# A change to a kernel

A Trainium2 kernel in raw Bass. Each change is traced through the code before it is run; then its result is given, and at the end why.

## The inputs

The reference program's inputs, by name, type and shape:

~~~text
x: float32 [8, 1024, 128]
adj: float32 [1024, 1024]
L0_gnn_W1: float32 [256, 128]
L0_gnn_b1: float32 [256]
L0_gnn_g1: float32 [256]
L0_gnn_be1: float32 [256]
L0_gnn_W2: float32 [128, 256]
L0_gnn_b2: float32 [128]
L0_gnn_g2: float32 [128]
L0_gnn_be2: float32 [128]
L1_gnn_W: float32 [128, 128]
L1_gnn_b_lin: float32 [128]
L1_gnn_b: float32 [128]
L2_gnn_W1: float32 [128, 128]
L2_gnn_b1: float32 [128]
L2_gnn_W2: float32 [128, 128]
L2_gnn_b2: float32 [128]
L3_gnn_W: float32 [128, 128]
L3_gnn_a: float32 [256, 1]
~~~

## The kernel

This version passes the check below. Parts that the changes do not touch are left out, as marked.

~~~python
from contextlib import ExitStack, contextmanager
import concourse.bass as bass
from concourse import mybir
ALU = mybir.AluOpType
ACT = mybir.ActivationFunctionType
F32 = mybir.dt.float32
BF16 = mybir.dt.bfloat16
AX_X = mybir.AxisListType.X
P = 128
N = 1024
NT = N // P
RETIRED = []
@contextmanager
def semaphore(nc, name):
# ... lines 15 to 21 left out
def load_adjacency(nc, S, adj, tag="0"):
    with semaphore(nc, "adj_loaded" + tag) as adj_loaded, nc.Block() as block:
# ... lines 24 to 29 left out
def build_constants(nc, S):
    with semaphore(nc, "filled") as filled, semaphore(nc, "selected") as selected, nc.Block() as block:
# ... lines 32 to 41 left out
def clear_reflectors(nc, S):
    with semaphore(nc, "v_cleared") as v_cleared, nc.Block() as block:
# ... lines 44 to 47 left out
def build_laplacian(nc, S, gcn=False):
    A, L, ident = S["adj"], S["L"], S["ident"]
    with ExitStack() as ctx:
        tag = "g" if gcn else "l"
        sem = lambda n: ctx.enter_context(semaphore(nc, tag + n))
        turned = [ctx.enter_context(nc.psum_tensor(f"{tag}lap_turned{k}", [P, 2, 512], F32)) for k in range(2)]
        drow = ctx.enter_context(nc.psum_tensor(tag + "lap_drow", [P, 2, 512], F32))
        st = ctx.enter_context(nc.sbuf_tensor(tag + "lap_stat", [P, 12, NT], F32))
        junk = ctx.enter_context(nc.sbuf_tensor(tag + "lap_junk", [P, N], F32))
        dg = ctx.enter_context(nc.sbuf_tensor(tag + "lap_diag", [P, NT, P], F32))
        rows, cols, diag, deg, root, rinv, tmp, half, pos, dd = (st[:, i, :] for i in range(10))
        tr_done, tr_copied, summed, deg_ready, root_ready, dg_ready, row_ready = map(
            sem, ("lap_tr_done", "lap_tr_copied", "lap_summed", "lap_deg_ready", "lap_root_ready", "lap_dg_ready", "lap_row_ready"))
        chain = sem("lap_chain")
# ... lines 62 to 73 left out
                last = nc.tensor.matmul(drow[:, t // 4, (t % 4) * P:(t % 4) * P + P], S["ones"][:, :], dg[:, t, :],
                                        start=True, stop=True)
# ... lines 76 to 128 left out
NB_P = 32
PADC = 5 * NB_P + 16
XC = N + 5 * NB_P + 1
FILL = {6: 8, 5: 10, 4: 10, 3: 10}
def tridiagonalise(nc, S):
    A, V, ident, ones = S["L"], S["V"], S["ident"], S["ones"]
    dB, eB, hinv = S["dB"], S["eB"], S["hinv"]
    with ExitStack() as ctx:
        sem = lambda n: ctx.enter_context(semaphore(nc, "tri_" + n))
        sb = lambda n, s, d=F32: ctx.enter_context(nc.sbuf_tensor("tri_" + n, s, d))
# ... lines 139 to 142 left out
        rowsum = sb("rowsum", [P, NT]); corr = sb("corr", [P, NT]); t1 = sb("t1", [P, NT]); qa = sb("qa", [P, NT]); q = sb("q", [P, NT])
        zS = sb("zS", [P, NB_P, NT]); BnS = sb("BnS", [P, NB_P, NT]); part = sb("part", [P, 1]); kp = sb("kp", [P, 1]); mu = sb("mu", [P, 1]); tiny = sb("tiny", [P, 1])
        sg = sb("sg", [P, 1]); rt = sb("rt", [P, 1]); S2 = sb("S2", [P, 1]); one_half = sb("one_half", [P, 2]); fl = sb("fl", [P, NB_P]); s4 = sb("s4", [P, NB_P, 2])
        pair = sb("pair", [P, NB_P, 2]); inv = sb("inv", [P, 2])
        prodb = sb("prodb", [P, NT * 2 * NB_P]); prodc = sb("prodc", [P, NT * 2 * NB_P]); tr = sb("tr", [P, NT * 32])
        Cw = sb("Cw", [P, NT, NB_P]); Hw = sb("Hw", [P, NB_P, NT]); Mw = sb("Mw", [P, NB_P, NT]); hot2 = sb("hot2", [P, NB_P]); half_M = sb("half_M", [P, NB_P, NT])
        eS = sb("eS", [P, NB_P]); tauS = sb("tauS", [P, NB_P]); dS = sb("dS", [P, NB_P]); dq = sb("dq", [P, NB_P]); kS = sb("kS", [P, NB_P]); DS = sb("DS", [P, N])
        low = sb("low", [P, P]); half = sb("half", [P, P])
# ... lines 151 to 154 left out
        pivot = lambda s: pbank[:, 2 * s:2 * s + 2]
        kappa = lambda s: kbank[:, s:s + 1]
        sigma_v = kbank[:, NB_P:NB_P + 1]
        names = ("x_ready", "norm_part", "norm_ready", "pivot_ready", "root_ready", "rows_ready", "coefs_ready", "mv_ready", "xm_ready", "inv_ready", "s4_ready",
                 "sM_ready", "vm_ready", "v_ready", "w_ready", "kappa_part", "kappa_ready", "z_ready", "c_ready", "Bn_ready", "pool_step", "chain",
                 "fl_ready", "Cf_ready", "sum_ready", "gx_ready", "t_ready", "vmc_ready", "zh_ready", "norm_again")
        handles = tuple(sem(n) for n in names)
        (x_ready, norm_part, norm_ready, pivot_ready, root_ready, rows_ready, coefs_ready, mv_ready, xm_ready, inv_ready, s4_ready,
         sM_ready, vm_ready, v_ready, w_ready, kappa_part, kappa_ready, z_ready, c_ready, Bn_ready, pool_step, chain,
         fl_ready, Cf_ready, sum_ready, gx_ready, t_ready, vmc_ready, zh_ready, norm_again) = handles
# ... lines 165 to 172 stand in the diff
        last_body = len(bodies) - 1
        few = lambda T: T <= 2
        norm_first = lambda T: T <= 3
        idle = lambda T: FILL.get(T, 0)
        def chunks(b):
            T = NT - b
            return [(m, c0, min(512, T * P - c0)) for m in range(T) for c0 in range(0, T * P, 512)]
        per_chunks = [len(chunks(bd[0])) if k != last_body else 0 for k, bd in enumerate(bodies)]
        count = [bd[2] for bd in bodies]
        chunks_before = [sum(per_chunks[i] * count[i] for i in range(k)) for k in range(len(bodies))]
        panels_before = [sum(count[:k]) for k in range(len(bodies))]
        xcol = lambda b: A[:, b:NT, XC:XC + 1].rearrange("p t o -> p (t o)")
        vcol = lambda b, s: A[:, b:NT, N + s:N + s + 1].rearrange("p t o -> p (t o)")
        wcol = lambda b, s: A[:, b:NT, N + NB_P + s:N + 3 * NB_P + s + 1:2 * NB_P]
        v_w = lambda b: A[:, b:NT, N:N + 2 * NB_P].rearrange("p t (f s) -> p t f s", f=2)
        w_v = lambda t, s: A[:, t, N + NB_P:N + 3 * NB_P].rearrange("p (f s) -> p f s", f=2)[:, :, 0:s]
        @block.gpsimd
        def _(pool):
# ... lines 191 to 199 left out
            for k, (b, it0, cnt, s0, s1) in enumerate(bodies):
                T = NT - b
                for it in range(cnt):
                    pool.wait_ge(window_ready, it + (panels_before[k] + 1))
                    for s in range(s0, s1):
# ... lines 205 to 220 left out
                        else:
# ... lines 222 to 225 left out
                            pool.wait_ge(pool_step, 3 * r + 2)
                            nc.gpsimd.tensor_tensor(Bc[:, b:NT], nB[:, b:NT], half_M[:, s, 0:T], ALU.mult).then_inc(pool_step, 1)
                        pool.wait_ge(vm_ready, r + 1)
                        nc.gpsimd.tensor_tensor(A[:, b:NT, N + s:N + s + 4 * NB_P + 1:2 * NB_P], vm[:, b:NT].unsqueeze(2).broadcast_to([P, T, 3]),
                                                Hw[:, s, 0:T].unsqueeze(2).broadcast_to([P, T, 3]), ALU.add).then_inc(v_ready, 1)
        @block.tensor
        def _(pe):
            def four(out, lhsT, rhs, start=True, stop=True):
# ... lines 234 to 250 stand in the diff
                                                        start=(t == 0), stop=(t == T - 1))
                            if t == T - 1:
# ... lines 253 to 267 stand in the diff
                            if r:
                                pe.wait_ge(w_ready, r)
                            four(rows(s), hot, w_v(b, s)).then_inc(rows_ready, 1)
                            for t in range(T):
                                last = four(coefs(s), A[:, b + t, XC:XC + 1].broadcast_to([P, 32]), w_v(b + t, s), start=(t == 0), stop=(t == T - 1))
                            last.then_inc(coefs_ready, 1)
                        for t in range(first, T):
# ... lines 275 to 288 left out
                        else:
                            pe.wait_ge(kappa_part, r + 1)
                            four(kappa(s), half[:, 0:32], kp[:, :]).then_inc(kappa_ready, 1)
                            four(c_sum, half[:, 0:32], kp[:, :], stop=False)
                        pe.wait_ge(z_ready, r + 1)
                        four(c_sum, hot2[:, s:s + 1].broadcast_to([P, 32]), zS[:, s, 0:1], start=False).then_inc(c_ready, 1)
                    if k == last_body:
                        continue
                    pe.wait_ge(w_ready, s1 - s0)
                    for f in range(2):
                        for t in range(T):
# ... lines 300 to 305 stand in the diff
                            pe.wait_ge(updated, it * per_chunks[k] + (chunks_before[k] + i - 2))
                        g = slice(2 * NB_P * (i % 2), 2 * NB_P * (i % 2 + 1))
                        nc.tensor.matmul(ring[i % 4][:, 0:w], PTa[g, (b + m) * P:(b + m + 1) * P], PTb[g, b * P + c0:b * P + c0 + w],
                                         start=True, stop=True).then_inc(prod_ready, 1)
            S_ = bodies[last_body][4] - bodies[last_body][3]
            pe.wait_ge(w_ready, S_)
# ... lines 312 to 345 stand in the diff
                        act.wait_ge(xm_ready, r + 1)
                        nc.scalar.activation(vm[:, b:NT], xm[:, b:NT], ACT.Copy, scale=inv[:, 1:2]).then_inc(vm_ready, 1)
                        if few(T):
                            act.wait_ge(s4_ready, r + 1)
                            act.wait_ge(vm_ready, r + 1)
                            nc.scalar.activation(vmc[:, b:NT], vm[:, b:NT], ACT.Copy, scale=s4[:, s, 1:2]).then_inc(vmc_ready, 1)
# ... lines 352 to 370 stand in the diff
            dve.wait_ge(low_ready, 7)
            V_.memset(tiny[:, :], 1e-30).then_inc(start_ready, 1)
            V_.memset(one_half[:, 0:1], 1.0).then_inc(start_ready, 1)
            V_.memset(one_half[:, 1:2], 0.5).then_inc(start_ready, 1)
            V_.memset(DS[:, :], 0.0).then_inc(start_ready, 1)
            V_.memset(eB[:, :], 0.0).then_inc(start_ready, 1)
            V_.memset(hinv[:, :], 0.0).then_inc(saved, 1)
            dve.wait_ge(start_ready, 5)
            V_.tensor_copy(DS[:, 0:1], A[:, 0, 0:1]).then_inc(start_ready, 1)
            V_.tensor_scalar(xcol(0), A[:, :, 0:1].rearrange("p t o -> p (t o)"), 0.5, None, ALU.mult).then_inc(start_ready, 1)
# ... lines 381 to 408 stand in the diff
                        c3 = lambda a: a[:, b * 2 * NB_P:b * 2 * NB_P + T * 2 * s].rearrange("p (t f s) -> p t f s", f=2, s=s)
                        spread = lambda a: a.rearrange("p (f s) -> p f s", f=2).unsqueeze(1).broadcast_to([P, T, 2, s])
                        trc = tr[:, 0:T * 32].rearrange("p (t m) -> p t m", m=32)[:, :, 0]
                        tm = t1[:, act_t] if s else trc
# ... lines 413 to 442 stand in the diff
                                k_t = mark(ins)
                            else:
                                ins.then_inc(t_ready, 1)
                            dve.wait_ge(inv_ready, r + 1)
                            V_.scalar_tensor_tensor(out=gx[:, act_t], in0=X, scalar=inv[:, 0:1], in1=H_, op0=ALU.mult, op1=ALU.add).then_inc(gx_ready, 1)
                            if s:
                                after(k_t)
                                after(k_c)
                                V_.tensor_tensor(tm, trc, corr[:, act_t], ALU.add).then_inc(t_ready, 1)
                            dve.wait_ge(fl_ready, r + 1)
                            V_.scalar_tensor_tensor(out=s4[:, s, :], in0=one_half[:, :], scalar=inv[:, 0:1], in1=f1.broadcast_to([P, 2]), op0=ALU.mult, op1=ALU.mult).then_inc(s4_ready, 1)
                            dve.wait_ge(t_ready, r + 1)
                            kk = mark(V_.tensor_tensor(qa[:, act_t], tm, Mw[:, s, 0:T], ALU.mult))
# ... lines 456 to 464 left out
                            after(kk)
                            kk = mark(V_.scalar_tensor_tensor(out=q[:, act_t], in0=qa[:, act_t], scalar=c4h, in1=Bc[:, act_t], op0=ALU.mult, op1=ALU.add))
                            if s:
                                after(k_f)
                            V_.scalar_tensor_tensor(out=z, in0=tm, scalar=c4, in1=colf, op0=ALU.mult, op1=ALU.add).then_inc(z_ready, 1)
                            dve.wait_ge(kappa_ready, r + 1)
                            dve.wait_ge(vmc_ready, r + 1)
# ... lines 472 to 512 stand in the diff
                                after(k_c)
                                k_c = mark(V_.tensor_reduce(corr[:, act_t], c3(prodc), mybir.AxisListType.XY, ALU.add))
                            dve.wait_ge(inv_ready, r + 1)
                            if not s:
# ... lines 517 to 523 stand in the diff
                                after(k_t)
                            dve.wait_ge(s4_ready, r + 1)
                            V_.scalar_tensor_tensor(out=x3[:, act_t], in0=tm, scalar=c4, in1=gx[:, act_t], op0=ALU.mult, op1=ALU.mult,
                                                    accum_out=kp[:, 0:1]).then_inc(kappa_part, 1)
                            dve.wait_ge(sM_ready, r + 1)
                            kk = mark(V_.tensor_tensor(qa[:, act_t], tm, sM[:, act_t], ALU.mult))
                            dve.wait_ge(pool_step, 3 * r + 3)
                            V_.scalar_tensor_tensor(out=z, in0=tm, scalar=c4, in1=fB[:, act_t], op0=ALU.mult, op1=ALU.add).then_inc(z_ready, 1)
                            after(kk)
                            kk = mark(V_.tensor_tensor(q[:, act_t], qa[:, act_t], Bc[:, act_t], ALU.add))
                            dve.wait_ge(kappa_ready, r + 1)
                            dve.wait_ge(vm_ready, r + 1)
# ... lines 536 to 546 stand in the diff
                    kk = mark(V_.tensor_tensor(eS[:, s0:s1], pair[:, s0:s1, 1], fl[:, s0:s1], ALU.mult))
                    mark(V_.tensor_tensor(dq[:, f0:s1], zS[:, f0:s1, 0], BnS[:, f0:s1, 0], ALU.subtract))
                    if s0 == 0:
                        mark(V_.tensor_tensor(dq[:, 0:1], zS[:, 0, 0:1], Cw[:, b, 0:1], ALU.subtract))
                    kd = mark(V_.tensor_tensor(tauS[:, s0:s1], pair[:, s0:s1, 1], s4[:, s0:s1, 0], ALU.mult))
                    if few(T):
                        kd = mark(V_.tensor_tensor(kS[:, s0:s1], kappas, s4[:, s0:s1, 1], ALU.mult))
                        kappas = kS[:, s0:s1]
                    after(kk)
                    kk = mark(V_.tensor_tensor(eS[:, s0:s1], pivots, eS[:, s0:s1], ALU.subtract))
                    after(kd)
                    V_.scalar_tensor_tensor(out=dS[:, s0:s1], in0=kappas, scalar=2.0, in1=dq[:, s0:s1], op0=ALU.mult, op1=ALU.subtract).then_inc(panel_done, 1)
# ... lines 559 to 572 stand in the diff
                        V_.tensor_tensor(a, a, ring[i % 4][:, 0:w], ALU.add).then_inc(updated, 1)
                    dve.wait_ge(saved, pn * 4 + 5)
            b = NT - 1
            L_ = NB_P - 1
            c3 = prodb[:, 0:2 * L_].rearrange("p (f s) -> p f s", f=2)
            dve.wait_ge(rows_ready, L_)
            dve.wait_ge(x_ready, L_)
            dve.wait_ge(w_ready, L_)
            dve.wait_ge(saved, 4 * sum(count) + 1)
            V_.tensor_tensor(c3, v_w(b)[:, 0, :, 0:L_], rows(L_).rearrange("p (f s) -> p f s", f=2), ALU.mult).then_inc(last_ready, 1)
            dve.wait_ge(last_ready, 1)
            V_.tensor_reduce(rowsum[:, b:NT], c3, mybir.AxisListType.XY, ALU.add).then_inc(last_ready, 1)
            dve.wait_ge(last_ready, 2)
            V_.tensor_tensor(DS[:, N - 1:N], Cw[:, b, NB_P - 1:NB_P], rowsum[:, b:NT], ALU.add).then_inc(last_ready, 1)
            V_.scalar_tensor_tensor(out=part[:, 0:1], in0=A[:, b, XC:XC + 1], scalar=2.0, in1=ident[:, P - 1:P], op0=ALU.mult, op1=ALU.mult)
# ... lines 588 to 594 stand in the diff
            dve.wait_ge(last_ready, 7)
EPS = 1e-5
NB = 8
D = 128
GR = NB * NT
def flat(ap):
    return ap.rearrange("p a c -> p (a c)")
def norm_relu(nc, S, tag):
    x, h = S["x"], S["h"]
    with ExitStack() as ctx:
        sem = lambda n: ctx.enter_context(semaphore(nc, f"ln{tag}_" + n))
        sb = lambda n, s: ctx.enter_context(nc.sbuf_tensor(f"ln{tag}_" + n, s, F32))
        tot = sb("tot", [P, GR]); mean = sb("mean", [P, GR]); ss = sb("ss", [P, GR]); var = sb("var", [P, GR])
        root = sb("root", [P, GR]); inv = sb("inv", [P, GR]); sq = sb("sq", [P, 2, NT, D])
        chain, centred, squared, summed, var_ready, root_ready = map(
            sem, ("chain", "centred", "squared", "summed", "var_ready", "root_ready"))
# ... lines 611 to 652 left out
def load_rows(nc, S, x):
    with semaphore(nc, "x_loaded") as x_loaded, nc.Block() as block:
# ... lines 655 to 659 left out
def store_rows(nc, S, out):
    with semaphore(nc, "out_stored") as out_stored, nc.Block() as block:
# ... lines 662 to 666 left out
def gcn_layer(nc, S, prm):
    x, h, aT = S["x"], S["h"], S["aT"]
    F2, CH, NC = 2, 512, 2 * NB
    with ExitStack() as ctx:
        sem = lambda n: ctx.enter_context(semaphore(nc, "gcn_" + n))
        sb = lambda n, s: ctx.enter_context(nc.sbuf_tensor("gcn_" + n, s, F32))
# ... lines 673 to 676 left out
        inv = sb("inv", [P, F2]); sc = sb("sc", [P, F2]); bi = sb("bi", [P, F2])
# ... lines 678 to 704 left out
                nc.tensor.transpose(psT[0][:, f, :], w1[:, f, :], S["ident"][:, :]).then_inc(w_turned, 1)
                nc.tensor.transpose(psT[0][:, 2 + f, :], w2[:, f * P:(f + 1) * P], S["ident"][:, :]).then_inc(w_turned, 1)
# ... lines 707 to 731 left out
                    last = nc.tensor.transpose(psT[i % 2][:, s, :], z[:, 0, i * CH + s * P:i * CH + (s + 1) * P], S["ident"][:, :])
# ... lines 733 to 737 left out
        def _(act):
# ... lines 739 to 741 left out
            with act.Fori(0, NB) as b:
# ... lines 743 to 746 left out
                for c in range(2):
                    for f in range(F2):
                        act.wait_ge(z_done, 4 * b + (2 * c + f + 5))
                        nc.scalar.activation(z[:, f, bass.ds(b * N + c * CH, CH)], psZ[2 * c + f][:, :], ACT.Identity,
                                             bias=vec[:, 0, f:f + 1]).then_inc(z_copied, 1)
# ... lines 752 to 811 left out
def attention_layer(nc, S, prm, dot):
    x, h, adj, ident = S["x"], S["h"], S["adj"], S["ident"]
    tag = "dot_" if dot else "gat_"
    T = NT
    ALL = NB * T
    with ExitStack() as ctx:
        sem = lambda n: ctx.enter_context(semaphore(nc, tag + n))
        sb = lambda n, s: ctx.enter_context(nc.sbuf_tensor(tag + n, s, F32))
# ... lines 820 to 823 left out
        tiny = sb("tiny", [P, 1]); mx = sb("mx", [P, NT]); nm = sb("nm", [P, NT]); sm = sb("sm", [P, NT]); ri = sb("ri", [P, NT]); s1 = sb("s1", [P, 2, NT]); s2 = sb("s2", [P, 2, N])
# ... lines 825 to 848 left out
        def _(pe):
# ... lines 850 to 852 left out
            def part(b, what):
# ... lines 854 to 889 left out
            def turn(G):
                pe.wait_ge(ex_ready, G + 1)
                for k in range(2):
                    if G:
                        pe.wait_ge(p_copied, 2 * G - 1 + k)
                    for u in range(4):
                        last = nc.tensor.transpose(psP[k][:, u * P:(u + 1) * P], pr[:, G % 2, (4 * k + u) * P:(4 * k + u + 1) * P], ident[:, :])
                    last.then_inc(p_turned, 1)
# ... lines 898 to 918 left out
        def _(act):
            def part(b, what):
# ... lines 921 to 960 left out
        def _(dve):
# ... lines 962 to 966 left out
                V.tensor_scalar(rep[:, :], S["ones"][:, :], cols[:, 1:2], None, ALU.mult).then_inc(rep_ready, 1)
# ... lines 968 to 974 left out
            def part(b, what):
# ... lines 976 to 985 left out
            def process(G):
# ... lines 987 to 997 left out
                else:
# ... lines 999 to 1003 left out
                    V.tensor_tensor_reduce(out=st, in0=m[:, :], in1=adj[:, t, :], scale=1.0, scalar=-3e38, op0=ALU.add, op1=ALU.max,
                                           accum_out=mx[:, t:t + 1]).then_inc(z_read, 1)
# ... lines 1006 to 1026 left out
def spectral_layer(nc, S, prm):
    x, h, U, UT = S["x"], S["h"], S["U"], S["UT"]
    with ExitStack() as ctx:
        sem = lambda n: ctx.enter_context(semaphore(nc, "spec_" + n))
        sb = lambda n, s: ctx.enter_context(nc.sbuf_tensor("spec_" + n, s, F32))
# ... lines 1032 to 1118 left out
                    last = nc.tensor.transpose(pst[t % 4][:, s // 4, (s % 4) * P:(s % 4 + 1) * P], src[:, s, t * P:(t + 1) * P], S["ident"][:, :])
# ... lines 1120 to 1130 left out
def back_transform(nc, S):
    V_, U = S["V"], S["U"]
    with ExitStack() as ctx:
        sem = lambda n: ctx.enter_context(semaphore(nc, "bt_" + n))
        sb = lambda n, s: ctx.enter_context(nc.sbuf_tensor("bt_" + n, s, F32))
# ... lines 1136 to 1140 left out
        rooted, scaled, gram_done, tri_ready, chain, mm, cp, vt_done, vt_copied, c_done, c_copied, u_done, u_sub, sel = (sem(k) for k in names)
        ident = S["ident"]
# ... lines 1143 to 1213 left out
            V.tensor_tensor(c1[:, :], c1[:, :], S["hinv"][:, :], ALU.mult).then_inc(rooted, 1)
# ... lines 1215 to 1251 left out
    dB, eB, nep, ne2p, lam, ident = S["dB"], S["eB"], S["nep"], S["ne2p"], S["lam"], S["ident"]
# ... lines 1253 to 1255 left out
    W = B * PTS
# ... lines 1257 to 1263 left out
        sem = lambda n: ctx.enter_context(semaphore(nc, "ev_" + n))
# ... lines 1265 to 1277 left out
        turned = ctx.enter_context(nc.psum_tensor("ev_turned", [P, 512], F32))[:, 0:NT]
        pairs = [ctx.enter_context(nc.psum_tensor(f"ev_pairs{k}", [P, 512], F32)) for k in range(2)]
        spread = [ctx.enter_context(nc.psum_tensor(f"ev_spread{k}", [P, 512], F32))[:, 0:ROWS * W] for k in range(2)] + [bank[:, 0:ROWS * W] for bank in pairs]
# ... lines 1281 to 1420 left out
                    def mark(ins):
                        nonlocal k
                        k += 1
                        ins.then_inc(chain, 1)
                        return k
                    def after(m):
                        dve.wait_ge(chain, m)
# ... lines 1428 to 1510 left out
        sem = lambda n: ctx.enter_context(semaphore(nc, "vec_" + n))
# ... lines 1512 to 1530 left out
        eS = sb("eS", [P, J]); thr = sb("thr", [P, J]); m1 = sb("m1", [P, 4]); prodS = sb("prodS", [P, 16]); one16 = sb("one16", [P, 16])
        chain, tables, gamma_ready, abs_ready, right_ready, right_scaled, z_ready, norm_ready, root_ready, factor_ready, scaled = map(
            sem, ("chain", "tables", "gamma_ready", "abs_ready", "right_ready", "right_scaled", "z_ready", "norm_ready", "root_ready", "factor_ready", "scaled"))
# ... lines 1534 to 1561 left out
            def mark(ins):
                n[0] += 1
                ins.then_inc(chain, 1)
                return n[0]
            def after(m):
                dve.wait_ge(chain, m)
# ... lines 1568 to 1824 left out
        S = {"ident": sb("ident", [P, P]), "ident16": sb("ident16", [P, P], BF16), "ones": sb("ones", [P, P]), "deg": sb("deg", [P, NT]),
             "x": sb("x", [P, GR, D])}
# ... lines 1827 to 1900 left out
~~~

## The check

Each version is built for the chip and then run in the instruction-level simulator with its race detector on. The run must end, and the outputs must be finite and agree with the reference within bounds. A version can fail by a data race, a semaphore race, a deadlock, NaN or inf, wrong values, a read of memory that it has not written, or a refusal by the build. The simulator fills memory that was never written with NaN and refuses most reads of bytes that still belong to an earlier tile.

## Change 1, to the kernel above

~~~diff
--- before.py
+++ after.py
@@ -165,8 +165,8 @@
         numbers = sorted(h.num for h in handles)
         starts = [i for i, v in enumerate(numbers) if i == 0 or numbers[i - 1] != v - 1]
         step_ranges = [range(numbers[i], numbers[j - 1] + 1) for i, j in zip(starts, starts[1:] + [len(numbers)])]
-        panel_done, saved, window_ready, turned, turned_copied, prod_ready, updated, start_ready, low_ready, last_ready = map(
-            sem, ("panel_done", "saved", "window_ready", "turned", "turned_copied", "prod_ready", "updated", "start_ready", "low_ready", "last_ready"))
+        panel_done, saved, window_ready, turned, turned_copied, prod_ready, updated, start_ready, low_ready, last_ready, tables_ready, first_part, first_norm, first_root, last_norm = map(
+            sem, ("panel_done", "saved", "window_ready", "turned", "turned_copied", "prod_ready", "updated", "start_ready", "low_ready", "last_ready", "tables_ready", "first_part", "first_norm", "first_root", "last_norm"))
         block = ctx.enter_context(nc.Block())
         LP = P // NB_P
         bodies = [(b, p, 1, 1 if b == p == 0 else 0, NB_P - 1 if (b, p) == (NT - 1, LP - 1) else NB_P) for b in range(NT) for p in range(LP)]
@@ -234,17 +234,30 @@
                 for g in range(4):
                     last = nc.tensor.matmul(out[32 * g:32 * g + 32, :], lhsT, rhs, start=start, stop=stop)
                 return last
+            def first_step(k):
+                b, s = bodies[k][0], bodies[k][3]
+                pe.wait_ge(tables_ready, k + 1)
+                pe.wait_ge(first_part, k + 1)
+                four(pivot(s), Hw[:, s, 0:1].broadcast_to([P, 32]), A[:, b, XC - 1:XC + 1])
+                four(sigma_v, ones[:, 0:32], part[:, :]).then_inc(first_norm, 1)
+            def rows_updated(k, t):
+                if k == 0:
+                    return 1
+                m = bodies[k][0] + t - bodies[k - 1][0]
+                return 1 + chunks_before[k - 1] + sum(c[0] <= m for c in chunks(bodies[k - 1][0]))
             pe.wait_ge(low_ready, 7)
             for k, (b, it0, cnt, s0, s1) in enumerate(bodies):
                 T = NT - b
                 for it in range(cnt):
                     pn = it + panels_before[k]
-                    pe.wait_ge(window_ready, pn + 1)
-                    pe.wait_ge(updated, it * per_chunks[k] + (chunks_before[k] + 1))
+                    if k == 0:
+                        first_step(k)
                     for s in range(s0, s1):
                         r = s - s0
                         hot = Hw[:, s, 0:1].broadcast_to([P, 32])
                         def product(t):
+                            if r == 0:
+                                pe.wait_ge(updated, rows_updated(k, t))
                             for g in range(4):
                                 cols = A[:, b + t, b * P:N].rearrange("p (c m) -> p c m", m=P)[:, :, 32 * g:32 * g + 32]
                                 last = nc.tensor.matmul(y[32 * g:32 * g + 32, 0:T * 32], A[:, b + t, XC:XC + 1].broadcast_to([P, 32]), cols,
@@ -253,15 +266,17 @@
                                 last.then_inc(mv_ready, 1)
                         if r:
                             pe.wait_ge(x_ready, r)
-                        four(pivot(s), hot, A[:, b, XC - 1:XC + 1]).then_inc(pivot_ready, 1)
+                            four(pivot(s), hot, A[:, b, XC - 1:XC + 1]).then_inc(pivot_ready, 1)
                         first = T if T <= 2 else 1
                         if not few(T):
                             for t in range(first):
                                 product(t)
-                        pe.wait_ge(norm_part, r + 1)
-                        four(sigma, ones[:, 0:32], part[:, :]).then_inc(norm_ready, 1)
+                        if r:
+                            pe.wait_ge(norm_part, r)
+                            four(sigma, ones[:, 0:32], part[:, :]).then_inc(norm_ready, 1)
                         if few(T):
-                            four(sigma_v, ones[:, 0:32], part[:, :]).then_inc(norm_again, 1)
+                            if r:
+                                four(sigma_v, ones[:, 0:32], part[:, :]).then_inc(norm_again, 1)
                             for t in range(first):
                                 product(t)
                         if s:
@@ -300,6 +315,8 @@
                             last = nc.tensor.transpose(ring[2 * f + t // 4][:, (t % 4) * P:(t % 4) * P + P],
                                                        A[:, b + t, N + NB_P * f:N + NB_P * f + 4 * NB_P], ident[:, :])
                         last.then_inc(turned, 1)
+                    pe.wait_ge(panel_done, pn + 1)
+                    first_step(k + 1)
                     pe.wait_ge(turned_copied, pn * 2 + 2)
                     for i, (m, c0, w) in enumerate(chunks(b)):
                         if i >= 4:
@@ -312,34 +329,45 @@
             pe.wait_ge(x_ready, S_)
             four(rows(NB_P - 1), Hw[:, NB_P - 1, 0:1].broadcast_to([P, 32]), w_v(NT - 1, NB_P - 1)).then_inc(rows_ready, 1)
             pe.wait_ge(last_ready, 4)
-            four(sigma, ones[:, 0:32], part[:, :]).then_inc(norm_ready, 1)
+            four(sigma, ones[:, 0:32], part[:, :]).then_inc(last_norm, 1)
             for c in range(2):
                 last = nc.tensor.matmul(ring[2 + c][:, :], ones[:, :], DS[:, c * 512:(c + 1) * 512], start=True, stop=True)
-            last.then_inc(norm_ready, 1)
+            last.then_inc(last_norm, 1)
         @block.scalar
         def _(act):
+            def tables(k):
+                rows_ = slice(bodies[k][1] * NB_P, (bodies[k][1] + 1) * NB_P)
+                nc.scalar.activation(Hw[:, :, 0], ident[:, rows_], ACT.Copy)
+                nc.scalar.activation(hot2[:, :], ident[:, rows_], ACT.Copy, scale=0.5)
+                nc.scalar.activation(Mw[:, :, 0], low[:, rows_], ACT.Copy)
+                nc.scalar.activation(half_M[:, :, 0], low[:, rows_], ACT.Copy, scale=0.5).then_inc(tables_ready, 1)
+            def first_root_of(k):
+                act.wait_ge(first_norm, k + 1)
+                nc.scalar.activation(mu[:, :], sigma_v, ACT.Sqrt, bias=tiny[:, :]).then_inc(first_root, 1)
             act.wait_ge(low_ready, 7)
+            act.wait_ge(start_ready, 7)
             for k, (b, it0, cnt, s0, s1) in enumerate(bodies):
                 T = NT - b
                 for it in range(cnt):
                     pn = it + panels_before[k]
                     r0 = it * NB_P + it0 * NB_P
                     i0 = it * NB_P + (b * P + it0 * NB_P)
+                    if k == 0:
+                        tables(k)
+                        first_root_of(k)
                     act.wait_ge(updated, it * per_chunks[k] + (chunks_before[k] + 1))
-                    act.wait_ge(saved, pn * 4 + 1)
-                    nc.scalar.activation(Hw[:, :, 0], ident[:, bass.ds(r0, NB_P)], ACT.Copy)
-                    nc.scalar.activation(hot2[:, :], ident[:, bass.ds(r0, NB_P)], ACT.Copy, scale=0.5)
-                    nc.scalar.activation(Mw[:, :, 0], low[:, bass.ds(r0, NB_P)], ACT.Copy)
-                    nc.scalar.activation(half_M[:, :, 0], low[:, bass.ds(r0, NB_P)], ACT.Copy, scale=0.5)
                     nc.scalar.activation(Cw[:, b:NT, :], A[:, b:NT, bass.ds(i0, NB_P)], ACT.Copy).then_inc(window_ready, 1)
                     for s in range(s0, s1):
                         r = s - s0
-                        act.wait_ge(norm_ready, r + 1)
-                        nc.scalar.activation(mu[:, :], sigma, ACT.Sqrt, bias=tiny[:, :]).then_inc(root_ready, 1)
+                        if r:
+                            act.wait_ge(norm_ready, r)
+                            nc.scalar.activation(mu[:, :], sigma, ACT.Sqrt, bias=tiny[:, :]).then_inc(root_ready, 1)
                         if not few(T):
                             act.wait_ge(s4_ready, r + 1)
                             nc.scalar.activation(sM[:, b:NT], half_M[:, s, 0:T], ACT.Copy, scale=s4[:, s, 0:1]).then_inc(sM_ready, 1)
                         else:
+                            if r == 0:
+                                act.wait_ge(window_ready, pn + 1)
                             act.wait_ge(fl_ready, r + 1)
                             nc.scalar.activation(Cf[:, b:NT], Cw[:, b:NT, s], ACT.Copy, scale=fl[:, s:s + 1]).then_inc(Cf_ready, 1)
                         act.wait_ge(inv_ready, r + 1)
@@ -352,19 +380,22 @@
                             tm = t1[:, b:NT] if s else tr[:, 0:T * 32].rearrange("p (t m) -> p t m", m=32)[:, :, 0]
                             act.wait_ge(t_ready, r + 1)
                             nc.scalar.activation(zh[:, b:NT], tm, ACT.Copy, scale=s4[:, s, 1:2]).then_inc(zh_ready, 1)
-                    act.wait_ge(panel_done, pn + 1)
                     W = s1 - s0
                     j0 = i0 + (s0 - 1)
-                    nc.scalar.activation(V[:, b:NT, bass.ds(j0, W)], A[:, b:NT, N + s0:N + s1], ACT.Copy).then_inc(saved, 1)
-                    nc.scalar.activation(eB[:, bass.ds(j0, W)], eS[:, s0:s1], ACT.Copy, scale=2.0).then_inc(saved, 1)
-                    nc.scalar.activation(hinv[:, bass.ds(j0, W)], tauS[:, s0:s1], ACT.Copy).then_inc(saved, 1)
-                    nc.scalar.activation(DS[:, bass.ds(i0 + s0, W)], dS[:, s0:s1], ACT.Copy).then_inc(saved, 1)
                     if k != last_body:
+                        act.wait_ge(w_ready, W)
+                        tables(k + 1)
                         act.wait_ge(turned, pn * 2 + 1)
                         for h in range((T + 3) // 4):
                             w = min(4, T - 4 * h) * P
                             last = nc.scalar.activation(PTa[:, (b + 4 * h) * P:(b + 4 * h) * P + w], ring[h][:, 0:w], ACT.Copy)
                         last.then_inc(turned_copied, 1)
+                        first_root_of(k + 1)
+                    act.wait_ge(panel_done, pn + 1)
+                    nc.scalar.activation(V[:, b:NT, bass.ds(j0, W)], A[:, b:NT, N + s0:N + s1], ACT.Copy).then_inc(saved, 1)
+                    nc.scalar.activation(eB[:, bass.ds(j0, W)], eS[:, s0:s1], ACT.Copy, scale=2.0).then_inc(saved, 1)
+                    nc.scalar.activation(hinv[:, bass.ds(j0, W)], tauS[:, s0:s1], ACT.Copy).then_inc(saved, 1)
+                    nc.scalar.activation(DS[:, bass.ds(i0 + s0, W)], dS[:, s0:s1], ACT.Copy).then_inc(saved, 1)
         @block.vector
         def _(dve):
             V_ = nc.vector
@@ -381,28 +412,48 @@
             dve.wait_ge(start_ready, 7)
             dve.wait_ge(saved, 1)
             V_.tensor_tensor(A[:, 0, XC:XC + 1], A[:, 0, XC:XC + 1], low[:, 0:1], ALU.mult).then_inc(updated, 1)
+            links = 0
+            def mark(ins):
+                nonlocal links
+                links += 1
+                ins.then_inc(chain, 1)
+                return links
+            def after(m):
+                dve.wait_ge(chain, m)
+            def norm(b, ready):
+                X = xcol(b)
+                V_.tensor_tensor_reduce(out=x2[:, b:NT], in0=X, in1=X, scale=1.0, scalar=0.0, op0=ALU.mult, op1=ALU.add,
+                                        accum_out=part[:, 0:1]).then_inc(ready, 1)
+            def first_pair(k):
+                b, s = bodies[k][0], bodies[k][3]
+                f1 = fl[:, s:s + 1]
+                dve.wait_ge(first_root, k + 1)
+                kk = mark(V_.reciprocal(rt[:, :], mu[:, :]))
+                k_sg = mark(V_.tensor_scalar(sg[:, :], pivot(s)[:, 1:2], 0.0, -0.5, ALU.is_ge, ALU.add))
+                after(kk)
+                kk = mark(V_.scalar_tensor_tensor(out=S2[:, :], in0=rt[:, :], scalar=sigma_v, in1=mu[:, :], op0=ALU.mult, op1=ALU.add))
+                ins = V_.tensor_scalar(f1, pivot(s)[:, 1:2], pivot(s)[:, 1:2], sigma_v, ALU.mult, ALU.is_lt)
+                if few(NT - b):
+                    ins.then_inc(fl_ready, 1)
+                elif s:
+                    mark(ins)
+                else:
+                    ins.then_inc(Bn_ready, 1)
+                after(kk)
+                after(k_sg)
+                kk = mark(V_.scalar_tensor_tensor(out=pair[:, s, :], in0=S2[:, :].broadcast_to([P, 2]), scalar=sg[:, :], in1=pivot(s), op0=ALU.mult, op1=ALU.add))
+                after(kk)
+                V_.reciprocal(inv[:, :], pair[:, s, :]).then_inc(inv_ready, 1)
+            dve.wait_ge(updated, 1)
+            norm(0, first_part)
+            first_pair(0)
             for k, (b, it0, cnt, s0, s1) in enumerate(bodies):
                 T = NT - b
                 act_t = slice(b, NT)
                 for it in range(cnt):
                     pn = it + panels_before[k]
-                    links = 0
-                    def mark(ins):
-                        nonlocal links
-                        links += 1
-                        ins.then_inc(chain, 1)
-                        return links
-                    def after(m):
-                        dve.wait_ge(chain, m)
-                    dve.wait_ge(window_ready, pn + 1)
-                    def norm(r):
-                        if r:
-                            dve.wait_ge(x_ready, r)
-                        X = xcol(b)
-                        V_.tensor_tensor_reduce(out=x2[:, act_t], in0=X, in1=X, scale=1.0, scalar=0.0, op0=ALU.mult, op1=ALU.add,
-                                                accum_out=part[:, 0:1]).then_inc(norm_part, 1)
-                    if norm_first(T):
-                        norm(0)
+                    if k == 0:
+                        dve.wait_ge(window_ready, 1)
                     for s in range(s0, s1):
                         r = s - s0
                         X = xcol(b); H_ = Hw[:, s, 0:T]; z = zS[:, s, 0:T]
@@ -413,30 +464,31 @@
                         f1 = fl[:, s:s + 1]; c4 = s4[:, s, 0:1]; c4h = s4[:, s, 1:2]
                         if few(T):
                             pre = r + 1 if s0 else r
-                            dve.wait_ge(pivot_ready, r + 1)
-                            k_sg = mark(V_.tensor_scalar(sg[:, :], pivot(s)[:, 1:2], 0.0, -0.5, ALU.is_ge, ALU.add))
-                            dve.wait_ge(norm_again, r + 1)
-                            V_.tensor_scalar(f1, pivot(s)[:, 1:2], pivot(s)[:, 1:2], sigma_v, ALU.mult, ALU.is_lt).then_inc(fl_ready, 1)
-                            dve.wait_ge(root_ready, r + 1)
-                            kk = mark(V_.reciprocal(rt[:, :], mu[:, :]))
-                            if s:
-                                dve.wait_ge(rows_ready, pre)
-                                k_b = mark(V_.tensor_tensor(c3(prodb), v_w(b)[:, :, :, 0:s], spread(rows(s)), ALU.mult))
-                            after(kk)
-                            kk = mark(V_.scalar_tensor_tensor(out=S2[:, :], in0=rt[:, :], scalar=sigma_v, in1=mu[:, :], op0=ALU.mult, op1=ALU.add))
-                            if s:
-                                dve.wait_ge(coefs_ready, pre)
-                                k_c = mark(V_.tensor_tensor(c3(prodc), v_w(b)[:, :, :, 0:s], spread(coefs(s)), ALU.mult))
-                            after(kk)
-                            after(k_sg)
-                            kk = mark(V_.scalar_tensor_tensor(out=pair[:, s, :], in0=S2[:, :].broadcast_to([P, 2]), scalar=sg[:, :], in1=pivot(s), op0=ALU.mult, op1=ALU.add))
-                            if s:
-                                after(k_b)
-                                V_.tensor_reduce(rowsum[:, act_t], c3(prodb), mybir.AxisListType.XY, ALU.add).then_inc(sum_ready, 1)
-                                after(k_c)
-                                k_c = mark(V_.tensor_reduce(corr[:, act_t], c3(prodc), mybir.AxisListType.XY, ALU.add))
-                            after(kk)
-                            V_.reciprocal(inv[:, :], pair[:, s, :]).then_inc(inv_ready, 1)
+                            if r:
+                                dve.wait_ge(pivot_ready, r)
+                                k_sg = mark(V_.tensor_scalar(sg[:, :], pivot(s)[:, 1:2], 0.0, -0.5, ALU.is_ge, ALU.add))
+                                dve.wait_ge(norm_again, r)
+                                V_.tensor_scalar(f1, pivot(s)[:, 1:2], pivot(s)[:, 1:2], sigma_v, ALU.mult, ALU.is_lt).then_inc(fl_ready, 1)
+                                dve.wait_ge(root_ready, r)
+                                kk = mark(V_.reciprocal(rt[:, :], mu[:, :]))
+                                if s:
+                                    dve.wait_ge(rows_ready, pre)
+                                    k_b = mark(V_.tensor_tensor(c3(prodb), v_w(b)[:, :, :, 0:s], spread(rows(s)), ALU.mult))
+                                after(kk)
+                                kk = mark(V_.scalar_tensor_tensor(out=S2[:, :], in0=rt[:, :], scalar=sigma_v, in1=mu[:, :], op0=ALU.mult, op1=ALU.add))
+                                if s:
+                                    dve.wait_ge(coefs_ready, pre)
+                                    k_c = mark(V_.tensor_tensor(c3(prodc), v_w(b)[:, :, :, 0:s], spread(coefs(s)), ALU.mult))
+                                after(kk)
+                                after(k_sg)
+                                kk = mark(V_.scalar_tensor_tensor(out=pair[:, s, :], in0=S2[:, :].broadcast_to([P, 2]), scalar=sg[:, :], in1=pivot(s), op0=ALU.mult, op1=ALU.add))
+                                if s:
+                                    after(k_b)
+                                    V_.tensor_reduce(rowsum[:, act_t], c3(prodb), mybir.AxisListType.XY, ALU.add).then_inc(sum_ready, 1)
+                                    after(k_c)
+                                    k_c = mark(V_.tensor_reduce(corr[:, act_t], c3(prodc), mybir.AxisListType.XY, ALU.add))
+                                after(kk)
+                                V_.reciprocal(inv[:, :], pair[:, s, :]).then_inc(inv_ready, 1)
                             dve.wait_ge(mv_ready, r + 1)
                             ins = V_.transpose(tr[:, 0:T * 32], y[:, 0:T * 32])
                             if s:
@@ -472,41 +524,40 @@
                             after(kk)
                             V_.scalar_tensor_tensor(out=X, in0=vmc[:, act_t], scalar=kappa(s), in1=q[:, act_t], op0=ALU.mult, op1=ALU.subtract).then_inc(x_ready, 1)
                             if s + 1 < s1:
-                                norm(r + 1)
+                                dve.wait_ge(x_ready, r + 1)
+                                norm(b, norm_part)
                             dve.wait_ge(c_ready, r + 1)
                             dve.wait_ge(v_ready, r + 1)
                             V_.scalar_tensor_tensor(out=wcol(b, s), in0=vcol(b, s).unsqueeze(2).broadcast_to([P, T, 2]), scalar=c_sum, in1=z.unsqueeze(2).broadcast_to([P, T, 2]),
                                                     op0=ALU.mult, op1=ALU.subtract).then_inc(w_ready, 1)
                         else:
-                            if not norm_first(T):
-                                norm(r)
-                            dve.wait_ge(pivot_ready, r + 1)
-                            k_sg = mark(V_.tensor_scalar(sg[:, :], pivot(s)[:, 1:2], 0.0, -0.5, ALU.is_ge, ALU.add))
-                            def turn():
-                                dve.wait_ge(mv_ready, r + 1)
-                                return mark(V_.transpose(tr[:, 0:T * 32], y[:, 0:T * 32]))
-                            dve.wait_ge(root_ready, r + 1)
-                            kk = mark(V_.reciprocal(rt[:, :], mu[:, :]))
+                            if r:
+                                if not norm_first(T):
+                                    dve.wait_ge(x_ready, r)
+                                    norm(b, norm_part)
+                                dve.wait_ge(pivot_ready, r)
+                                k_sg = mark(V_.tensor_scalar(sg[:, :], pivot(s)[:, 1:2], 0.0, -0.5, ALU.is_ge, ALU.add))
+                                dve.wait_ge(root_ready, r)
+                                kk = mark(V_.reciprocal(rt[:, :], mu[:, :]))
                             if s:
                                 dve.wait_ge(rows_ready, r + 1 if s0 else r)
                                 k_b = mark(V_.tensor_tensor(c3(prodb), v_w(b)[:, :, :, 0:s], spread(rows(s)), ALU.mult))
-                            after(kk)
-                            kk = mark(V_.scalar_tensor_tensor(out=S2[:, :], in0=rt[:, :], scalar=sigma, in1=mu[:, :], op0=ALU.mult, op1=ALU.add))
-                            ins = V_.tensor_scalar(f1, pivot(s)[:, 1:2], pivot(s)[:, 1:2], sigma, ALU.mult, ALU.is_lt)
-                            if s:
-                                mark(ins)
-                            else:
-                                ins.then_inc(Bn_ready, 1)
+                            if r:
+                                after(kk)
+                                kk = mark(V_.scalar_tensor_tensor(out=S2[:, :], in0=rt[:, :], scalar=sigma, in1=mu[:, :], op0=ALU.mult, op1=ALU.add))
+                                mark(V_.tensor_scalar(f1, pivot(s)[:, 1:2], pivot(s)[:, 1:2], sigma, ALU.mult, ALU.is_lt))
                             if s:
                                 after(k_b)
                                 k_b = mark(V_.tensor_reduce(rowsum[:, act_t], c3(prodb), mybir.AxisListType.XY, ALU.add))
-                            after(kk)
-                            kk = mark(V_.scalar_tensor_tensor(out=pair[:, s, :], in0=S2[:, :].broadcast_to([P, 2]), scalar=sg[:, :], in1=pivot(s), op0=ALU.mult, op1=ALU.add))
+                            if r:
+                                after(kk)
+                                kk = mark(V_.scalar_tensor_tensor(out=pair[:, s, :], in0=S2[:, :].broadcast_to([P, 2]), scalar=sg[:, :], in1=pivot(s), op0=ALU.mult, op1=ALU.add))
                             if s:
                                 dve.wait_ge(coefs_ready, r + 1 if s0 else r)
                                 k_c = mark(V_.tensor_tensor(c3(prodc), v_w(b)[:, :, :, 0:s], spread(coefs(s)), ALU.mult))
-                            after(kk)
-                            V_.reciprocal(inv[:, :], pair[:, s, :]).then_inc(inv_ready, 1)
+                            if r:
+                                after(kk)
+                                V_.reciprocal(inv[:, :], pair[:, s, :]).then_inc(inv_ready, 1)
                             if s:
                                 after(k_b)
                                 V_.tensor_tensor(BnS[:, s, 0:T], Cw[:, act_t, s], rowsum[:, act_t], ALU.add).then_inc(Bn_ready, 1)
@@ -517,7 +568,8 @@
                                 dve.wait_ge(Bn_ready, r + 1)
                             V_.tensor_scalar(c4, inv[:, 0:1], f1, None, ALU.mult).then_inc(s4_ready, 1)
                             k_t = mark(V_.scalar_tensor_tensor(out=gx[:, act_t], in0=X, scalar=inv[:, 0:1], in1=H_, op0=ALU.mult, op1=ALU.add))
-                            k_t = turn()
+                            dve.wait_ge(mv_ready, r + 1)
+                            k_t = mark(V_.transpose(tr[:, 0:T * 32], y[:, 0:T * 32]))
                             after(k_t)
                             if s:
                                 k_t = mark(V_.tensor_tensor(tm, trc, corr[:, act_t], ALU.add))
@@ -536,11 +588,15 @@
                             after(kk)
                             V_.scalar_tensor_tensor(out=X, in0=vm[:, act_t], scalar=kappa(s), in1=q[:, act_t], op0=ALU.mult, op1=ALU.subtract).then_inc(x_ready, 1)
                             if norm_first(T) and s + 1 < s1:
-                                norm(r + 1)
+                                dve.wait_ge(x_ready, r + 1)
+                                norm(b, norm_part)
                             dve.wait_ge(c_ready, r + 1)
                             dve.wait_ge(v_ready, r + 1)
                             V_.scalar_tensor_tensor(out=wcol(b, s), in0=vcol(b, s).unsqueeze(2).broadcast_to([P, T, 2]), scalar=c_sum, in1=z.unsqueeze(2).broadcast_to([P, T, 2]),
                                                     op0=ALU.mult, op1=ALU.subtract).then_inc(w_ready, 1)
+                    if k != last_body:
+                        dve.wait_ge(x_ready, s1 - s0)
+                        norm(bodies[k + 1][0], first_part)
                     kappas = kbank[:, s0:s1]
                     pivots = pbank[:, 2 * s0:2 * s1].rearrange("p (s o) -> p s o", o=2)[:, :, 1]
                     f0 = max(s0, 1)
@@ -559,14 +615,17 @@
                     if k == last_body:
                         continue
                     after(kk)
-                    dve.wait_ge(x_ready, s1 - s0)
+                    dve.wait_ge(panel_done, pn + 1)
                     dve.wait_ge(turned, pn * 2 + 2)
                     for h in range((T + 3) // 4):
                         w = min(4, T - 4 * h) * P
                         last = V_.tensor_copy(PTb[:, (b + 4 * h) * P:(b + 4 * h) * P + w], ring[2 + h][:, 0:w])
                     last.then_inc(turned_copied, 1)
+                    dve.wait_ge(tables_ready, pn + 2)
                     for numbers_ in step_ranges:
                         dve.sem_clear(numbers_)
+                    links = 0
+                    first_pair(k + 1)
                     for i, (m, c0, w) in enumerate(chunks(b)):
                         dve.wait_ge(prod_ready, it * per_chunks[k] + (chunks_before[k] + i + 1))
                         a = A[:, b + m, b * P + c0:b * P + c0 + w]
@@ -588,7 +647,7 @@
             dve.wait_ge(last_ready, 3)
             V_.tensor_tensor(DS[:, :].rearrange("p (t m) -> p t m", m=P), DS[:, :].rearrange("p (t m) -> p t m", m=P), ident[:, :].unsqueeze(1).broadcast_to([P, NT, P]),
                              ALU.mult).then_inc(last_ready, 1)
-            dve.wait_ge(norm_ready, L_ + 2)
+            dve.wait_ge(last_norm, 2)
             V_.tensor_copy(eB[:, N - 2:N - 1], sigma).then_inc(last_ready, 1)
             V_.tensor_copy(dB[:, 0:512], ring[2][:, :]).then_inc(last_ready, 1)
             V_.tensor_copy(dB[:, 512:N], ring[3][:, :]).then_inc(last_ready, 1)
~~~

### Trace

1. Hunks in order.
   - Names: five new semaphores (`tables_ready`, `first_part`, `first_norm`, `first_root`, `last_norm`), not in `handles`.
   - PE: `first_step`, `rows_updated`. The panel's opening waits go, step r=0 no longer makes pivot and sigma, and `product` waits on `updated` per row.
   - PE panel end: waits `panel_done`, then `first_step(k + 1)`. The tail uses `last_norm`.
   - ACT: `tables(k)` writes column 0 of `Hw`, `Mw`, `half_M`, and `hot2`. `first_root_of` writes `mu`. Saves move behind the PTa copy.
   - DVE: `mark` is hoisted, `norm(b, ready)` and `first_pair(k)` are new, r=0 blocks become conditional, `window_ready` is waited only at k=0.
   - DVE panel end: `norm(..., first_part)`, waits on `panel_done` and `tables_ready`, the clear, `first_pair(k + 1)`.

2. Start, k=0, s0=1. DVE masks x (`updated`=1), waits for it, and norms into `part` (`first_part`=1). ACT passes `low_ready` 7 and `start_ready` 7 (5+2 increments), writes the tables (`tables_ready`=1) and waits `first_norm` 1. PE waits 1 and 1, writes `pivot(1)` and `sigma_v`, and increments `first_norm`. ACT's root gives `first_root`=1 and DVE proceeds. ACT then passes `updated` 1 and gives `window_ready`=1, for which DVE waits. There is no cycle. `tiny` is covered by `start_ready`. The fill of column XC-1 is in left-out lines; PE still follows `low_ready` 7 and, through `first_part`, DVE's masking.

3. Counts inside a panel. `pivot_ready`, `norm_ready`, `norm_again`, `norm_part` and `root_ready` now increment only for r≥1, and each wait is for r. With norm_first, `norm(b, norm_part)` after step r makes count r+1, which step r+1 expects; otherwise it runs at r≥1. `inv_ready` gets its first increment from `first_pair`, as does `fl_ready` when few. Non-few s=0 gives `Bn_ready`=1. At k=0, s=1 the flag goes to `mark`, and `BnS` gives `Bn_ready`=1. All match the r+1 waits.

4. Does an r=0 step use an undefined `kk`, `k_b` or `k_c`? For s≥1 with r=0 only k=0 exists, non-few: `k_b` and `k_c` are set under `if s`, and the later `after(kk)` follows `kk = mark(... qa ...)`. In few, s≥1 implies r≥1. `links` is zeroed once per clear and `first_pair` continues from it, so chain numbers agree.

5. The clear of `step_ranges`. Can it overtake a wait or an increment? PE's last step wait is `w_ready` s1-s0, before the transposes; DVE waits `turned` 2pn+2. ACT's last is the new `act.wait_ge(w_ready, W)`, and its `tables(k+1)` gives `tables_ready` k+2, for which DVE waits before clearing. Pool's last wait, `vm_ready`, precedes `v_ready`, which DVE consumed. DVE's chain marks are covered by the final `after(kk)`, its `w_ready` increments by ACT's wait.

6. Can anything touch a step semaphore early in the next panel? PE's `first_step` uses none, and its first `mv_ready` needs `updated` beyond `1 + chunks_before[k-1]`, which DVE gives only after the clear. ACT's `first_root_of` uses none and then waits for all chunks. Pool waits `window_ready`, later still. `first_pair` follows the clear in DVE order. These close together.

7. Panel-end cycle. DVE gives `first_part`, then `panel_done`, then waits `turned`, which PE gives after `w_ready`. ACT needs `w_ready`, then `turned` 2pn+1, and copies. PE needs `panel_done`, `tables_ready` k+2, `first_part` k+2: all available. Its `first_norm` frees ACT, whose `first_root` frees DVE before the chunks. ACT saves after that, and DVE's `saved` wait of 4pn+5 is 1+4(pn+1). It drains.

8. Tables rewritten while read? `Hw` is read by Pool for v (before `v_ready`), by PE for pivot and rows (consumed by DVE), by DVE for gx. `hot2` ends at `c_ready`; `Mw` and `half_M` feed v and x. The last w instruction follows all of them, and ACT waits `w_ready` W. DVE's next `H_` read follows `tables_ready`.

9. `part`, `mu`, `pair`, `fl`, `inv`. `part` is rewritten after `x_ready` s1-s0; PE's last reading was finished before the root that led to that x, and few also waited `norm_again`. `mu` was read before that x. `fl` and `pair` are read by the panel-end vector instructions before `panel_done`, and `first_pair` comes after its wait. ACT's `Cf` reading of `fl` is before `w_ready`. Does xcol change between the early norm and its old place? The chunks write columns below N only, so the value is the same.

10. PSUM. The Trainium skill (PSUM) says two engines on one bank and quadrant at once raise a collision even at disjoint columns. `first_step` writes pbank and kbank; DVE's reads of `pivots` and `kappas` end at `panel_done`, for which PE waits. ACT reads `sigma_v` after `first_norm`, DVE after `first_root`; PE is meanwhile in `ring`. The next pivot needs `x_ready`. The sigma_v start follows completed kappa groups.

11. Early rows. Take b=0 to b=0, T=8: 16 chunks, k=1, t=0 waits 1+0+2=3, both halves of row 0; t=7 waits 17. Crossing b=0 to 1 (k=4): t=0 gives m=1, `chunks_before[3]`=48, 1+48+4=53. The last t waits for all chunks. T=2 to T=2: two chunks, t=0 waits one. The rows read are finished, and DVE writes only others. PE writes `y` while DVE reads `ring`; whether y has its own bank is in left-out lines. The filler matmuls are also left out, placed after the loop that reaches t=T-1.

12. The lost `window_ready` wait on DVE. Non-few: `Cw` is first read at s≥1, after `sM_ready` of s=0, an ACT instruction issued behind Cw. The Trainium skill (PSUM, Engine vs sequencer instructions) calls ScalarE's queue strict FIFO, and an engine increment fires on completion. Few: ACT waits its own `window_ready` before Cf. Moved saves: V reads the v columns before ACT's next window copy, and Pool writes them after `window_ready`. eS, tauS and dS are rewritten after `saved`.

13. Tail. `norm_ready` L_+2 becomes `last_norm` 2, with exactly two increments. Rows count 30+1 = L_. Operands and shapes keep their earlier legal forms. Five more semaphores against the 256 on the core, of which some are reserved, is small; the live total is not printed.

14. Weighing: no fault follows from the printed lines. The riskiest access is PE's row-wise read of A during the updates, closed by `pe.wait_ge(updated, rows_updated(k, t))`; next the clear, closed by `dve.wait_ge(tables_ready, pn + 2)`. What remains is the unseen bank layout and filler. The forecast is a pass.

Verdict before the run: it passes the check (chance of passing: 80 in 100).

### Result

The version passed the check. It also gave the right result on a Trainium2 chip.

## Why change 1 passed

A near version failed with a data race:

~~~text
RaceCondition: Single-core race (core 0)
READ(tri_Cw) without proper synchronization with prior op WRITE(tri_Cw) which is Activation instruction #2921, but this READ is only synchronized with Activation instructions through #2916.
Prior Instruction I-95411 : ACT Activation wait:S[tri_updated]>=237 out=[dt.float32@tri_Cw_set+192:[[256, 128], [1, 64]]] in=[dt.float32@L_set+7968:[[9600, 128], [1200, 2], [1, 32]], 0, 1, 0] func=ActivationFunctionType.Copy  update:S[tri_window_ready]++1
[cut]
~~~

From that version to this one:

~~~diff
--- before.py
+++ after.py
@@ -367,4 +367,6 @@
                             nc.scalar.activation(sM[:, b:NT], half_M[:, s, 0:T], ACT.Copy, scale=s4[:, s, 0:1]).then_inc(sM_ready, 1)
                         else:
+                            if r == 0:
+                                act.wait_ge(window_ready, pn + 1)
                             act.wait_ge(fl_ready, r + 1)
                             nc.scalar.activation(Cf[:, b:NT], Cw[:, b:NT, s], ACT.Copy, scale=fl[:, s:s + 1]).then_inc(Cf_ready, 1)
~~~

The weak point is the first step of a panel with `few(T)`. `first_pair` now increments `fl_ready` from DVE, which waits for `window_ready` only at k=0. Before the change, DVE's wait for `window_ready` in every panel came before its `fl_ready`, so ACT's `act.wait_ge(fl_ready, r + 1)` also covered the write of `Cw`. That link is gone. The replacement is `if r == 0: act.wait_ge(window_ready, pn + 1)`, ahead of the `Cf` copy that reads `Cw[:, b:NT, s]`.

The near version differs only by lacking that wait. Its message names the `tri_Cw` write that increments `tri_window_ready`, with `S[tri_updated]>=237`. The six larger T give 64+56+48+40+16+12 = 236 chunks, so 237 is `chunks_before[k] + 1` for the first T=2 panel, the first with `few(T)`. The read was ordered only through #2916, before write #2921. The reader is likely the `Cf` activation, as the message is cut.

The deciding rule comes from the message: a read needs synchronization with the earlier write even where, as is likely here, both stand on ACT. The Trainium skill, in "VectorE: DVE Perf Modes", reports a stale same-engine operand on ScalarE too, for an accumulator output. This exact pair on a chip is not run.

With T above 2 and k ≥ 1, `sM_ready` comes from an ACT instruction behind the `Cw` copy, before DVE's first read.

The trace in hindsight. The forecast was right. Step 12 decided it: it listed the lost `window_ready` wait and closed the few case with ACT's own wait, the one line that the near version lacks. Step 14 ranked the row-wise read of A and the clear as riskier and did not name `Cf`.

Recounted: `start_ready` 5+2 = 7; `rows_updated` 3, 17 and 53; rows 30+1 = 31 = `L_`; `saved` 4pn+5.

Steps 2, 11 and 14 left open what unprinted lines hold: the fill of column XC-1, the bank of `y` and the filler matmuls. The pass in the simulator and the right result on the chip show no failure there in these runs; the layout itself stays unprinted.

To carry over. When a reordering drops one engine's wait on a semaphore, list every read that it protected through a later increment, including reads on the very engine that wrote the data. In raw Bass such a same-engine read still needs a wait or an explicit drain that covers the write, directly or through another engine.
